# A change to a kernel

A Trainium2 kernel in raw Bass. Each change is traced through the code before it is run; then its result is given, and at the end why.

## The inputs

The reference program's inputs, by name, type and shape:

~~~text
x: float32 [64, 64, 128]
ctx_1024: float32 [64, 64, 128]
g_xattn: float32 [2]
g_ffn: float32 [2]
L0_xattn_Wq: float32 [128, 128]
L0_xattn_Wk: float32 [128, 128]
L0_xattn_Wv: float32 [128, 128]
L0_xattn_Wo: float32 [128, 128]
L0_ffn_ln1_w: float32 [2, 128]
L0_ffn_ln1_b: float32 [2, 128]
L0_ffn_ln2_w: float32 [2, 128]
L0_ffn_ln2_b: float32 [2, 128]
L0_ffn_wq: float32 [2, 128, 128]
L0_ffn_wk: float32 [2, 128, 128]
L0_ffn_wv: float32 [2, 128, 128]
L0_ffn_wo: float32 [2, 128, 128]
L0_ffn_bq: float32 [2, 128]
L0_ffn_bk: float32 [2, 128]
L0_ffn_bv: float32 [2, 128]
L0_ffn_bo: float32 [2, 128]
L0_ffn_gate_w: float32 [2, 128, 8]
L0_ffn_gate_b: float32 [2, 8]
L0_ffn_e_w1: float32 [2, 8, 128, 512]
L0_ffn_e_b1: float32 [2, 8, 512]
L0_ffn_e_w2: float32 [2, 8, 512, 128]
L0_ffn_e_b2: float32 [2, 8, 128]
L1_xattn_Wi_w: float32 [8, 384]
L1_xattn_Wi_b: float32 [8]
L1_xattn_Wf_w: float32 [8, 384]
L1_xattn_Wf_b: float32 [8]
L1_xattn_gn_w: float32 [128]
L1_xattn_gn_b: float32 [128]
L1_ffn_weight_int8: int8 [128, 128]
L1_ffn_weight_scale: float32 [128, 1]
L1_ffn_bias: float32 [128]
~~~

## The kernel

This version passes the check below. Parts that the changes do not touch are left out, as marked.

~~~python
from contextlib import ExitStack
import concourse.bass as bass
from concourse import mybir
P = 128
NSEQ, SEQ, D = 64, 64, 128
TOK = NSEQ * SEQ
NT = TOK // P
SPT = P // SEQ
HEADS, HD = 16, 8
MH, MHD = 8, 16
NE, DFF = 8, 512
CH = DFF // P
BLK = 512
NB = TOK // BLK
# ... lines 15 to 21 stand in the diff
CHT = NT // NCH
QW = QT * P
TURN = P
NTURN = (2 * TOK + (TURN - 1) * NE) // TURN
# ... lines 26 to 46 left out
def seen(eng, sem, value):
    if isinstance(value, int) and value <= 0:
        return
    eng.wait_ge(sem, value)
# ... lines 51 to 73 left out
def chained(eng, segments, hooks=(), n=NT, unroll=4):
# ... lines 75 to 78 left out
    def at(i):
# ... lines 80 to 108 left out
def build(nc, A, out):
    with ExitStack() as ctx:
        def sb(name, shape, dt=F32):
            return ctx.enter_context(nc.sbuf_tensor(name, shape, dt))
# ... lines 113 to 116 left out
        def tile(buf, t):
            return buf[:, bass.ds(t * P, P)]
# ... lines 119 to 121 left out
        inner, h_t = inner_all[:, 0:TOK], h_all[:, 0:TOK]
# ... lines 123 to 131 left out
        wg_t = sb("wg_t", [P, 2, 2 * MH])
# ... lines 133 to 136 left out
        rowb = sb("rowb", [P, 5 * D + 20])
        tg = sb("tg", [P, 4])
        coef = sb("coef", [P, 4])
# ... lines 140 to 149 stand in the diff
        block_ones = sb("block_ones", [P, P])
        block_tri = sb("block_tri", [P, P])
        delta = sb("delta", [P, MH, SEQ])
# ... lines 153 to 157 left out
        before = sb("before", [NSEQ, NSEQ])
# ... lines 159 to 173 left out
        xcts = sb("xcts", [P, 2, 2, P])
        xts, cts = xcts[:, :, 0, :], xcts[:, :, 1, :]
        ctx_in = sb("ctx_in", [P, 2, D])
# ... lines 177 to 184 stand in the diff
        rowmax = sb("rowmax", [P, 2, HEADS])
        work = sb("work", [P, 2 * CH * BLK])
        wraw = work[:, 2048:2560].rearrange("p (k d) -> p k d", k=4)
        hx = work[:, 0:2 * BLK].rearrange("p (b n) -> p b n", b=2)
        onehot_b = work[:, :].rearrange("p (b j n) -> p b j n", b=4, n=P)
        tw1s = work[:, 0:2 * DFF].rearrange("p (b n) -> p b n", b=2)
# ... lines 191 to 197 stand in the diff
        shifted = work[:, 0:2048].rearrange("p (b n) -> p b n", b=2)
        probs = work[:, 2048:4096].rearrange("p (b n) -> p b n", b=2)
        w1s = work[:, 0:2 * DFF].rearrange("p (b n) -> p b n", b=2)
# ... lines 201 to 205 left out
        recip = sb("recip", [P, 2, HEADS])
# ... lines 207 to 270 left out
        ps_s = psum("ps_s", 1024)
        ps_t = psum("ps_t", 1024)
# ... lines 273 to 275 left out
        ps_v = psum("ps_v", 512)
        x_d = nc.dram_tensor("x_rows", (TOK, D), F32, kind="Internal").ap()
        y_d = nc.dram_tensor("y_rows", (YROWS, D), F32, kind="Internal").ap()
        ps_s3 = ps_s[:, :].rearrange("p (r n) -> p r n", r=2)
        names = """weights_loaded b2b_loaded ffn_w_loaded pool_const setup_t setup_copied dve_setup
        bn_done stat_link vare_ready std_ready rstd_ready xn_ready xt_ready xts_ready ctx_used
        scores_begun proj_ready k_ready qk_ready kbd_ready vbd_ready scores_ready max_ready shifted_ready probs_ready
        pt_ready pts_ready yt_ready yts_ready o_ready recip_ready y_ready outp_ready x_updated bias_added
        pre_tr pre_sb logits_ps logits_sb route_link route_exp mask_ready rank_ps slot_link onehots_ready inv_used rows_known xa_stored turn_tr turn_x turn_w1 turn_w2 turn_hid turn_gelu turn_out turn_y first_added xg0_loaded xg1_loaded xg2_loaded xg3_loaded y0_stored y1_stored y2_stored y3_stored in0_loaded in1_loaded in2_loaded in3_loaded hmean_ready seqlog_ready
        place_ps place_link tables_ready w1s_ready w2s_ready hs_ready quad_hid quad_gelu quad_out quad_added
        rows_ps rows_added
        xg_tr cg_tr xg_sb cg_sb gates_ps gates_sb gate_link gexp_ready gln_ready
        csum_ps avec_ready adiag_ready a_ready d_ready ctil_ready qcopy_ready col_ready sum_ready cent_ready sqsum_ready gained negmd_ready emd_ready
# ... lines 289 to 291 left out
        S = {n: sem(n) for n in names.split()}
# ... lines 293 to 301 left out
        CH_CROSS, CH_EARLY, CH_LATE, CH_PRE0, CH_SELF1, CH_PRE1, CH_MLSTM, CH_NORM1 = range(8)
        AT_MEANS, AT_ROOT, AT_RSTD = NT - 2, NT - 1, NT
        AT_MEANS2, AT_ROOT2, AT_RSTD2 = NT + 7, NT + 8, NT + 9
        ATT = {"x": 0, 0: NT, 1: 2 * NT, "m": 3 * NT}
        TB = {"x": 0, 0: NT, 1: 2 * NT}
        UPD = {"x": 0, 0: NT, 1: 4 * NT, "m": 5 * NT}
# ... lines 308 to 336 left out
        for name, at in row_loads:
# ... lines 338 to 345 left out
        for name, at in (("g_xattn", R_G), ("g_ffn", R_G + 2)):
# ... lines 347 to 364 left out
        def _(sp):
# ... lines 366 to 369 left out
            def late_loads():
                for dst, src in small_loads:
                    sp.dma_start(dst, src).then_inc(S["late_loaded"], 16)
                sp.dma_start(b2b[:, :, :], A["L0_ffn_e_b2"][0:1, :, :].to_broadcast([P, NE, D])
                             ).then_inc(S["b2b_loaded"], 16)
            def ctx_load(base):
                def fn(t, par):
                    if isinstance(t, int) and t == 2:
                        late_loads()
                    seen(sp, S["ctx_used"], base + t - 1)
                    sp.dma_start(ctx_in[:, par, :], ctx_v[bass.ds(t, 1), :, :].rearrange("a p d -> p (a d)")
                                 ).then_inc(ctx_loaded[par], 16)
# ... lines 382 to 402 left out
            sp.wait_ge(S["x_updated"], UPD[0] + NT + 2 * NT)
# ... lines 404 to 421 left out
        def _(pool):
            n = [0]
            def fresh(ins):
                n[0] += 1
                ins.then_inc(S["pool_const"], 1)
                pool.wait_ge(S["pool_const"], n[0])
            def select(ap, pattern, base, mult, cmp=ALU.is_ge, fill=0.0):
                fresh(pool.affine_select(out=ap, in_=ap, compare_op=cmp, fill=fill, base=base,
                                         pattern=pattern, channel_multiplier=mult))
            fresh(pool.memset(ident[:, :], 0.0))
            select(ident[:, :], [[-1, P]], 0, 1, ALU.not_equal, 1.0)
            fresh(pool.memset(ones_row[:, :], 1.0))
            CONSTS.append(n[0])
            def head_mask(buf, hh, hd, width, rows_):
                for part_no in range(P // rows_):
                    part = buf[part_no * rows_:(part_no + 1) * rows_, :, :]
                    fresh(pool.memset(part, 1.0))
                    select(part, [[-hd, hh], [0, width]], 0, 1)
                    select(part, [[hd, hh], [0, width]], hd - 1, -1)
            fresh(pool.memset(vst[:, :, :, :, :, :], 0.0))
            for half in range(2):
# ... lines 443 to 452 stand in the diff
                    select(part, [[0, 8], [-1, SEQ]], 0, 1, ALU.is_ge, NEG)
                fresh(pool.memset(ones_b[:, :], 1.0))
                fresh(pool.memset(lower[:, :], 1.0))
                select(lower[:, :], [[1, P]], -1, -1)
                fresh(pool.iota(col_no[:, :], pattern=[[1, P]], base=0, channel_multiplier=0,
                                allow_small_or_imprecise_dtypes=True))
                fresh(pool.iota(turn_col[:, :], pattern=[[1, NTURN]], base=0, channel_multiplier=0,
                                allow_small_or_imprecise_dtypes=True))
                fresh(pool.iota(row_no[:, :], pattern=[[P, NT]], base=0, channel_multiplier=1,
                                allow_small_or_imprecise_dtypes=True))
                fresh(pool.iota(turn_no[:, :, :], pattern=[[1, NTURN], [0, NE]], base=0, channel_multiplier=0,
                                allow_small_or_imprecise_dtypes=True))
                fresh(pool.memset(sum_a[:, :, :], 0.0))
                fresh(pool.memset(sum_b[:, :, :], 0.0))
                fresh(pool.iota(iota8[:, :, :], pattern=[[0, NT], [1, NE]], base=0, channel_multiplier=0,
                                allow_small_or_imprecise_dtypes=True))
                fresh(pool.memset(upto_a[:, :], 0.0))
                fresh(pool.memset(upto_b[:, :], 0.0))
                CONSTS.append(n[0])
            def other_constants():
# ... lines 473 to 487 left out
                for half in range(2):
                    a, b = half * 64, (half + 1) * 64
                    fresh(pool.memset(block_ones[a:b, a:b], 1.0))
                    fresh(pool.memset(block_tri[a:b, a:b], 1.0))
                    select(block_tri[a:b, a:b], [[1, 64]], 0, -1)
                    select(delta[a:b, :, :], [[0, MH], [-1, SEQ]], 0, 1, ALU.not_equal, 1.0)
                fresh(pool.memset(before[:, :], 1.0))
                select(before[:, :], [[1, NSEQ]], -1, -1)
                fresh(pool.memset(ones_seq[:, :], 1.0))
                fresh(pool.iota(place_no[:, :], pattern=[[1, PLACES]], base=0, channel_multiplier=0,
                                allow_small_or_imprecise_dtypes=True))
                fresh(pool.iota(pair_no[:, :, :], pattern=[[1, NQUAD], [0, NE]], base=0, channel_multiplier=0,
                                allow_small_or_imprecise_dtypes=True))
                fresh(pool.iota(dump_col[:, :], pattern=[[0, NQUAD], [SEQ, QUAD]], base=TOK, channel_multiplier=0,
                                allow_small_or_imprecise_dtypes=True))
                fresh(pool.iota(col_off[:, :], pattern=[[0, NQUAD], [-SEQ, QUAD]], base=-TOK, channel_multiplier=SEQ,
                                allow_small_or_imprecise_dtypes=True))
                fresh(pool.memset(inner_all[:, TOK:TOK + QN], 0.0))
                fresh(pool.memset(h_all[:, TOK:TOK + QN], 0.0))
                CONSTS.append(n[0])
# ... lines 508 to 518 stand in the diff
                    if l == 0:
                        pool.wait_ge(S["inner_ready"], t + 1)
                    else:
                        pool.wait_ge(S["xn_ready"], SELF1 + t + 1)
                    pool.tensor_tensor(tile(inner, t), tile(inner, t), obias[:, l, :], ALU.add
                                       ).then_inc(S["bias_added"], 1)
                return fn
# ... lines 526 to 530 left out
            def fetch(t):
                for c, dst in enumerate((y_first, y_second)):
                    pool.indirect_dma_start(tile(dst, t), None, y_d, bass.IndirectOffsetOnAxis(slot_of[:, c, t:t + 1], 0)
                                            ).then_inc(in_loaded[t // (NT // 4)], 16)
            routing_constants()
            chained(pool, [[(2, kbd_step(ATT["x"])), None], [(2, kbd_step(ATT[0])), (4, bias_step(0))]])
# ... lines 537 to 560 left out
            pool.wait_ge(S["pre_sb"], 2 * NB)
            pipeline(pool, [(0, quad_rows), (1, second_weights)], NQUAD, 2)
            def query_copy(t, par):
                seen(pool, S["scores_ready"], ATT["m"] + t - 1)
                pool.tensor_copy(qts[:, par, :], h_t[:, bass.ds(t * P, P)]).then_inc(S["qcopy_ready"], 1)
# ... lines 566 to 580 left out
            pool.wait_ge(S["xg_sb"], NB)
# ... lines 582 to 597 left out
        def _(act):
            for dst, src in first_loads:
                act.dma_start(dst, src).then_inc(S["weights_loaded"], 16)
            k = [0]
            def copied(dst, src):
                k[0] += 1
                act.wait_ge(S["setup_t"], k[0])
                nc.scalar.copy(dst, src).then_inc(S["setup_copied"], 1)
# ... lines 606 to 609 left out
            def take_over(t):
# ... lines 611 to 615 left out
                for dst, src in moves.get(t, ()):
                    nc.scalar.copy(dst, src).then_inc(S["setup_copied"], 1)
            def evac_t(base, l, vk, both):
                def fn(t, par):
                    act.wait_ge(S["xt_ready"], TB[base] + t + 1)
                    if vk is None:
                        if isinstance(t, int):
                            take_over(t)
                        i = nc.scalar.copy(xcts[:, par, :, :].rearrange("p a k -> p (a k)"), ps_x[:, 0:2 * P])
                    else:
                        i = nc.scalar.activation(xts[:, par, :], ps_x[:, 0:P], ACT.Identity,
                                                 bias=vec(vk + 1, l), scale=vec(vk, l))
                    i.then_inc(S["xts_ready"], 1)
                return fn
            def evac_qkv(base, l):
                def fn(t, par, slot):
                    act.wait_ge(S["proj_ready"], ATT[base] + t + 1)
                    seen(act, S["scores_ready"], ATT[base] + t - 1)
                    dst = kts[:, par, :, :].rearrange("p s k -> p (s k)")
                    if l is None:
                        nc.scalar.copy(dst, ps_a[:, P:2 * P]).then_inc(S["k_ready"], 1)
                    else:
                        nc.scalar.activation(dst, ps_a[:, P:2 * P], ACT.Identity, bias=vec(5, l)
                                             ).then_inc(S["k_ready"], 1)
                    if l is None:
                        nc.scalar.copy(qts[:, par, :], ps_a[:, 0:P]).then_inc(S["qk_ready"], 1)
                    else:
                        nc.scalar.activation(qts[:, par, :], ps_a[:, 0:P], ACT.Identity, bias=vec(4, l)
                                             ).then_inc(S["qk_ready"], 1)
                    for g in range(2):
                        h_ = slice(64 * g, 64 * g + 64)
                        i = nc.scalar.copy(vst[h_, slot, :, :, g, 0:HD],
                                           ps_a[h_, 2 * P:3 * P].rearrange("p (s j d) -> p s j d", s=SPT, d=HD))
                    i.then_inc(S["vbd_ready"], 1)
                return fn
            def exp_step(base):
                def fn(t, par):
                    act.wait_ge(S["shifted_ready"], ATT[base] + t + 1)
                    nc.scalar.activation(probs[:, par, :], shifted[:, par, :], ACT.Exp, scale=HD ** -0.5
                                         ).then_inc(S["probs_ready"], 1)
                return fn
            def evac_pt(base):
                def fn(t, par):
                    act.wait_ge(S["pt_ready"], ATT[base] + t + 1)
                    nc.scalar.copy(probs_t[:, par, :], ps_t[:, :]).then_inc(S["pts_ready"], 1)
                return fn
            def evac_yt(base):
                def fn(t, par):
                    act.wait_ge(S["yt_ready"], ATT[base] + t + 1)
                    nc.scalar.copy(yts[:, par, :], ps_v[:, P:2 * P]).then_inc(S["yts_ready"], 1)
                return fn
            def inner_step(t, par):
                nc.scalar.activation(tile(inner, t), tile(x_res, t), ACT.Identity, bias=nbias[:, bass.ds(t, 1)],
                                     scale=rstd[:, bass.ds(t, 1)]).then_inc(S["inner_ready"], 1)
# ... lines 670 to 673 left out
            def pre_affine(g):
                act.wait_ge(S["pre_tr"], g + 1)
                seen(act, S["logits_ps"], g - 1)
                nc.scalar.activation(hx[:, g % 2, :], (ps_x, ps_a)[g % 2][:, :], ACT.Identity, bias=vec(3, 0),
                                     scale=vec(2, 0)).then_inc(S["pre_sb"], 1)
            def seq_affine(g):
                act.wait_ge(S["pre_tr"], NB + g + 1)
                nc.scalar.activation(h_t[:, g * BLK:(g + 1) * BLK], (ps_x, ps_a)[g % 2][:, :], ACT.Identity,
                                     bias=vec(3, 1), scale=vec(2, 1)).then_inc(S["pre_sb"], 1)
            def turn_affine(t, par):
                act.wait_ge(S["turn_tr"], t + 1)
                nc.scalar.activation(txs[:, par, :], (ps_x, ps_a)[par][:, 0:TURN], ACT.Identity, bias=vec(3, 0),
                                     scale=vec(2, 0)).then_inc(S["turn_x"], 1)
# ... lines 687 to 692 left out
            def row_std(k, a=0, b=NT, twice=False):
                act.wait_ge(S["vare_ready"], k + 1)
                n_ = 2 if twice else 1
                nc.scalar.activation(stds[:, 0:n_, a:b], vares[:, 0:n_, a:b], ACT.Sqrt).then_inc(S["std_ready"], 1)
# ... lines 697 to 710 left out
            row_std(CH_PRE1)
            for g in range(NB):
                seq_affine(g)
            route_exp(1, NSEQ, 1)
            def first_weights(t, par):
                seen(act, S["quad_hid"], t - 1)
                e = act.value_load(expert_of[0:1, bass.ds(t, 1)], min_val=0, max_val=NE - 1)
                nc.scalar.copy(w1s[:, par, :].unsqueeze(1), w1[:, bass.ds(e, 1), :])
# ... lines 719 to 721 left out
            def quad_gelu(t, par):
                act.wait_ge(S["quad_hid"], t + 1)
                seen(act, S["quad_out"], t - 1)
                for c in range(CH):
                    i = nc.scalar.activation(gels[:, par, c * QN:(c + 1) * QN], (ps_s, ps_t)[par][:, c * QN:(c + 1) * QN],
                                             ACT.Gelu, bias=b1s[:, par, c:c + 1])
                i.then_inc(S["quad_gelu"], 1)
# ... lines 729 to 738 stand in the diff
            nc.scalar.activation(gtmp[:, :, :], gtmp[:, :, :], ACT.Exp).then_inc(S["gexp_ready"], 1)
            act.wait_ge(S["gexp_ready"], 1)
            nc.scalar.activation(gtmp[:, :, :], gtmp[:, :, :], ACT.Ln, bias=1.0).then_inc(S["gln_ready"], 1)
            def keys(t, par):
                seen(act, S["scores_ready"], ATT["m"] + t - 1)
                for h in range(4):
                    i = nc.scalar.activation(km16[:, par, :, h, :], inner[:, bass.ds(t * P, P)].rearrange("p (s k) -> p s k", s=SPT),
                                             ACT.Copy, scale=kmask4[:, h, 0:1])
                i.then_inc(S["kbd_ready"], 1)
            def decay_exp(t, par):
                act.wait_ge(S["shifted_ready"], ATT["m"] + t + 1)
                seen(act, S["ctil_ready"], t - 1)
                nc.scalar.activation(probs[:, par, 0:512], shifted[:, par, 0:512], ACT.Exp).then_inc(S["d_ready"], 1)
            def evac_ctil(t, par):
                act.wait_ge(S["pt_ready"], ATT["m"] + t + 1)
                nc.scalar.copy(probs_t[:, par, 0:512], (ps_a, ps_x)[par][:, :]).then_inc(S["pts_ready"], 1)
            def copy_col(t, par):
                act.wait_ge(S["o_ready"], ATT["m"] + t + 1)
# ... lines 757 to 763 left out
            act.wait_ge(S["cg_sb"], NB)
            pipeline(act, [(8, copy_col), (9, square), (6, evac_ctil), (3, decay_exp), (2, keys)])
            act.wait_ge(S["negmd_ready"], 1)
            nc.scalar.activation(csum[:, :, :], csum[:, :, :], ACT.Exp, scale=-1.0).then_inc(S["emd_ready"], 1)
            act.wait_ge(S["gve_ready"], 1)
            nc.scalar.activation(gtmp[:, :, :], lsig[:, :, :], ACT.Sqrt, scale=1.0 / MHD).then_inc(S["gstd_ready"], 1)
            row_std(CH_NORM1)
            act.wait_ge(S["nbias_ready"], 3)
            for t in range(NT):
                nc.scalar.activation(tile(inner, t), tile(x_res, t), ACT.Identity, bias=nbias[:, t:t + 1],
                                     scale=rstd[:, t:t + 1]).then_inc(S["xn_ready"], 1)
# ... lines 775 to 787 left out
        def _(pe):
            pe.wait_ge(S["pool_const"], CONSTS[0])
            pe.wait_ge(S["weights_loaded"], 16 * len(first_loads))
            def mm(o, a, b, start=True, stop=True):
                return nc.tensor.matmul(o, a, b, start=start, stop=stop, skip_group_check=True)
# ... lines 793 to 795 left out
            mm(ps_v[:, 0:20], ones_row[:, :], rows[:, 512:532]).then_inc(S["setup_t"], 1)
            pe.wait_ge(S["setup_copied"], 2)
            def setup_piece(t):
                seat = ps_x[:, 2 * P:4 * P]
                if t == 3:
                    pe.wait_ge(S["dve_setup"], 2)
                    nc.tensor.transpose(seat[:, 0:78], vecs[:, :], ident[0:78, 0:78])
                    mm(seat[:, 80:96], wg_raw[:, 0, :], ident[0:16, 0:16])
                    mm(seat[:, 96:112], wg_raw[:, 1, :], ident[0:16, 0:16], True, False)
                    mm(seat[:, 96:112], wg_raw[:, 2, :], ident[0:16, 0:16], False, True)
                    nc.tensor.transpose(seat[:, P:2 * P], w8f[:, :], ident[:, :])
                elif t in (4, 5):
                    mm(seat, ones_row[:, :], rows[:, (t - 4) * 256:(t - 3) * 256])
                elif t == 6:
                    for l in range(LAYERS):
                        mm(seat[:, l * D:(l + 1) * D], vec(6, l).to_broadcast([P, P]), wself[:, l, 3, :], True, False)
                        mm(seat[:, l * D:(l + 1) * D], ones_row[:, :], rows[:, R_BO + l * D:R_BO + (l + 1) * D],
# ... lines 813 to 818 stand in the diff
            def transposes(base, nbase):
                def fn(t, par):
# ... lines 821 to 826 stand in the diff
                w = (lambda k: wx[:, k, :]) if l is None else (lambda k: wself[:, l, k, :])
                def fn(t, par):
                    pe.wait_ge(S["xts_ready"], TB[base] + t + 1)
                    src = xts[:, par, :] if l is not None else cts[:, par, :]
                    mm(ps_a[:, P:2 * P], w(1), src)
                    mm(ps_a[:, 0:P], w(0), xts[:, par, :])
                    wv = w(2).rearrange("p (j g d) -> p g j d", g=2, d=HD)
                    for s in range(SPT):
                        for g in range(2):
                            at = 2 * P + s * SEQ
                            i = mm(ps_a[64 * g:64 * g + 64, at:at + SEQ].rearrange("p (j d) -> p j d", d=HD),
# ... lines 838 to 859 stand in the diff
                    pe.wait_ge(S["probs_ready"], ATT[base] + t + 1)
                    for j in range(HEADS // 2):
                        i = nc.tensor.transpose(ps_t[:, j * P:(j + 1) * P], probs[:, par, j * P:(j + 1) * P], ident[:, :])
                    i.then_inc(S["pt_ready"], 1)
                return fn
            def weigh(base):
                def fn(t, par, slot):
                    pe.wait_ge(S["pts_ready"], ATT[base] + t + 1)
                    for j in range(HEADS // 2):
                        for s in range(SPT):
                            i = mm(ps_o[64 * s:64 * s + 64, j * 2 * (HD + 1):(j + 1) * 2 * (HD + 1)],
                                   probs_t[:, par, j * P + s * SEQ:j * P + (s + 1) * SEQ],
                                   vst[:, slot, s, j, :, :].rearrange("p g d -> p (g d)"))
                    i.then_inc(S["o_ready"], 1)
                return fn
            def transpose_y(base):
                def fn(t, par):
                    pe.wait_ge(S["y_ready"], ATT[base] + t + 1)
                    nc.tensor.transpose(ps_v[:, P:2 * P], y[:, par, :], ident[:, :]).then_inc(S["yt_ready"], 1)
                return fn
            def out_project(base, l):
                def fn(t, par):
                    pe.wait_ge(S["yts_ready"], ATT[base] + t + 1)
                    mm(ps_v[:, 0:D], yts[:, par, :], wx[:, 3, :] if l is None else wself[:, l, 3, :]
                       ).then_inc(S["outp_ready"], 1)
# ... lines 885 to 893 stand in the diff
                for q in range(SUB):
                    i = nc.tensor.transpose((ps_x, ps_a)[g % 2][:, q * P:(q + 1) * P], tile(h_t, g * SUB + q), ident[:, :])
                i.then_inc(S["pre_tr"], 1)
            def seq_transpose(g):
                pe.wait_ge(S["xn_ready"], PRE1 + (g + 1) * SUB)
                seen(pe, S["pre_sb"], NB + g - 1)
                for q in range(SUB):
# ... lines 901 to 903 left out
            def pre_logits(g):
                pe.wait_ge(S["pre_sb"], g + 1)
                for q in range(SUB):
                    t = g * SUB + q
                    i = mm(ps_o[:, t * NE:(t + 1) * NE], hx[:, g % 2, q * P:(q + 1) * P], gatew[:, 0, :])
                i.then_inc(S["logits_ps"], 1)
            def ranks():
# ... lines 911 to 913 left out
                mm(ps_x[:, 0:NT * NE], ones_b[:, :], m).then_inc(S["rank_ps"], 1)
# ... lines 915 to 951 left out
            pe.wait_ge(S["hmean_ready"], NB)
            mm(ps_a[0:NSEQ, 0:NE], hmean[:, :], gatew[:, 1, :]).then_inc(S["seqlog_ready"], 1)
            pe.wait_ge(S["route_link"], ROUTE_AT(1, ROUTE_COUNTS))
            mm(ps_a[0:NSEQ, 0:NE], before[:, :], counts[:, :])
            mm(ps_a[:, NE:2 * NE], ones_seq[:, :], counts[:, :]).then_inc(S["place_ps"], 1)
# ... lines 957 to 960 left out
            mm(ps_x[:, 2 * PLACES:2 * PLACES + NSEQ], b2w[:, :], cw_t[:, :]).then_inc(S["place_ps"], 1)
# ... lines 962 to 984 left out
            for b in range(NB):
                seen(pe, S["rows_added"], b - 1)
                for k in range(SUB):
                    c = (b * SUB + k) * P
                    i = nc.tensor.transpose(ps_s3[:, b % 2, k * P:(k + 1) * P], inner[:, c:c + P], ident[:, :])
                i.then_inc(S["rows_ps"], 1)
            def context_group(g):
                pe.wait_ge(ctx_loaded[g % 2], 8 * NT + 16 * (g // 2 + 1))
                seen(pe, S["cg_sb"], g - 1)
                for q in range(SUB):
                    i = nc.tensor.transpose((ps_o, ps_v)[g % 2][:, q * P:(q + 1) * P], ctx4[:, g % 2, q, :], ident[:, :])
                i.then_inc(S["cg_tr"], 1)
            def x_group(g):
                pe.wait_ge(S["xn_ready"], MLSTM + (g + 1) * SUB)
                seen(pe, S["xg_sb"], g - 1)
                for q in range(SUB):
# ... lines 1001 to 1011 stand in the diff
               rows[:, R_GI:R_GI + 16].unsqueeze(1).to_broadcast([1, NT, 16]), True, False)
# ... lines 1013 to 1021 stand in the diff
               ).then_inc(S["csum_ps"], 1)
            pe.wait_ge(S["avec_ready"], 1)
            def decay_step(t, par):
                pe.wait_ge(S["adiag_ready"], t + 1)
                seen(pe, S["shifted_ready"], ATT["m"] + t - 1)
                a = ps_t[:, par * 512:(par + 1) * 512]
                mm(a, identb[:, :], causal[:, :, :].rearrange("p a b -> p (a b)"), True, False)
                mm(a, block_ones[:, :], adiag[:, par, :, :].rearrange("p a b -> p (a b)"), False, True
                   ).then_inc(S["a_ready"], 1)
            def scores16(t, par):
                pe.wait_ge(S["qcopy_ready"], t + 1)
                pe.wait_ge(S["kbd_ready"], ATT["m"] + t + 1)
                seen(pe, S["ctil_ready"], t)
                pe.sem_inc(S["scores_begun"], 1)
                for s in range(SPT):
                    for r in range(2):
                        h_ = slice(64 * r, 64 * r + 64)
                        i = mm(ps_s3[64 * s:64 * s + 64, r, 0:4 * SEQ], qts[h_, par, s * SEQ:(s + 1) * SEQ],
                               km16[h_, par, s, :, :].rearrange("p h k -> p (h k)"))
                i.then_inc(S["scores_ready"], 1)
# ... lines 1042 to 1048 left out
            def weigh16(t, par):
                pe.wait_ge(S["pts_ready"], ATT["m"] + t + 1)
# ... lines 1051 to 1063 left out
            mm(ps_v[:, 0:1], ones_row[:, :], am1[:, 0:1]).then_inc(S["scale_ps"], 1)
# ... lines 1065 to 1079 left out
        def _(dve):
            V = nc.vector
            def sums_step(src, need=None, base=0):
                def sums(t, par):
                    if need:
                        dve.wait_ge(S[need], base + t + 1)
                    V.bn_stats(stats[:, bass.ds(t, 1), :].rearrange("p a s -> p (a s)"), tile(src, t)
                               ).then_inc(S["bn_done"], 1)
                return sums
# ... lines 1089 to 1118 left out
            def norm_step(src, base, tb, scale):
                def fn(t, par):
                    if isinstance(t, int):
                        seen(dve, S["xt_ready"], TB[tb] + t - 1)
                    V.tensor_scalar(xn[:, par, :], tile(src, t), mean[:, bass.ds(t, 1)], scale[:, bass.ds(t, 1)],
                                    ALU.subtract, ALU.mult).then_inc(S["xn_ready"], 1)
                return fn
            def shift_step(base):
                def fn(t, par):
                    dve.wait_ge(S["scores_ready"], ATT[base] + t + 1)
                    s3 = ps_s[:, :].rearrange("p (h k) -> p h k", k=SEQ)
                    V.tensor_reduce(rowmax[:, par, :], s3, AXX, ALU.max).then_inc(S["max_ready"], 1)
                    dve.wait_ge(S["max_ready"], ATT[base] + t + 1)
                    V.tensor_tensor(shifted[:, par, :].rearrange("p (h k) -> p h k", k=SEQ), s3,
                                    rowmax[:, par, :].unsqueeze(2).to_broadcast([P, HEADS, SEQ]), ALU.subtract
                                    ).then_inc(S["shifted_ready"], 1)
                return fn
            def y_step(base):
                def fn(t, par):
                    dve.wait_ge(S["o_ready"], ATT[base] + t + 1)
                    o3_ = ps_o[:, 0:HEADS * (HD + 1)].rearrange("p (h d) -> p h d", h=HEADS)
                    V.reciprocal(recip[:, par, :].unsqueeze(2), o3_[:, :, HD:HD + 1]).then_inc(S["recip_ready"], 1)
                    dve.wait_ge(S["recip_ready"], ATT[base] + t + 1)
                    V.tensor_tensor(y[:, par, :].rearrange("p (h d) -> p h d", h=HEADS), o3_[:, :, 0:HD],
                                    recip[:, par, :].unsqueeze(2).to_broadcast([P, HEADS, HD]), ALU.mult
                                    ).then_inc(S["y_ready"], 1)
                return fn
            def add_step(base, dst, scale):
                def fn(t, par):
                    dve.wait_ge(S["outp_ready"], ATT[base] + t + 1)
                    if base != "x":
                        dve.wait_ge(S["bias_added"], base * NT + t + 1)
                    V.scalar_tensor_tensor(tile(dst, t), ps_v[:, 0:D], scale, tile(dst, t), ALU.mult, ALU.add
# ... lines 1152 to 1160 stand in the diff
                    k[0] += 1
                    i.then_inc(S["route_link"], 1)
                    dve.wait_ge(S["route_link"], k[0])
                r = slice(0, rows_)
                lg, c1, c2 = logits[r, 0:n, :], cw[r, 0:n, :], oneh[r, 0:n, :]
                def wide(v):
                    return v[r, 0:n].unsqueeze(2).to_broadcast([rows_, n, NE])
# ... lines 1168 to 1196 left out
            def seq_norm(g):
                if g >= 2:
                    dve.wait_ge(S["pre_tr"], NB + g - 1)
# ... lines 1200 to 1203 left out
            def seq_sum(g):
                dve.wait_ge(S["pre_sb"], NB + g + 1)
# ... lines 1206 to 1208 left out
            def top_step():
                dve.wait_ge(S["logits_ps"], NB)
# ... lines 1211 to 1260 left out
            def turn_weights(t, par, slot_):
# ... lines 1262 to 1267 left out
                V.tensor_copy(tw1s[:, par, :].unsqueeze(1), w1[:, bass.ds(e, 1), :]).then_inc(S["turn_w1"], 1)
# ... lines 1269 to 1275 left out
            def combine(t):
                V.scalar_tensor_tensor(tile(inner, t), tile(y_first, t), tw1[:, t:t + 1], tile(inner, t),
                                       ALU.mult, ALU.add).then_inc(S["x_updated"], 1)
            def combine_second(t):
                dve.wait_ge(S["x_updated"], UPD[0] + NT + 2 * (t // 4 * 4) + min(4, NT - t // 4 * 4) + t % 4)
                V.scalar_tensor_tensor(tile(inner, t), tile(y_second, t), tw2[:, t:t + 1], tile(inner, t),
                                       ALU.mult, ALU.add).then_inc(S["x_updated"], 1)
# ... lines 1283 to 1300 left out
            dve.wait_ge(S["x_updated"], UPD[0] + NT)
# ... lines 1302 to 1318 left out
            for q in range(0, NT, 4):
# ... lines 1320 to 1324 left out
                for t in range(q, q + 4):
                    dve.wait_ge(S["x_updated"], UPD[0] + NT + 2 * q + 4 + t - q + 1)
# ... lines 1327 to 1329 left out
            dve.wait_ge(S["x_updated"], UPD[1] + NT)
# ... lines 1331 to 1398 left out
            dve.wait_ge(S["rows_added"], NB)
# ... lines 1400 to 1407 left out
            def m_bias(g):
                dve.wait_ge(S["xn_ready"], MLSTM + (g + 1) * SUB)
# ... lines 1410 to 1419 left out
            V.tensor_copy(gates[:, :, :].rearrange("p t n -> p (t n)"), ps_t[:, 0:NT * 16]).then_inc(S["gates_sb"], 1)
# ... lines 1421 to 1430 left out
            def decay_shift(t, par):
                dve.wait_ge(S["a_ready"], t + 1)
                a3 = ps_t[:, par * 512:(par + 1) * 512].rearrange("p (h k) -> p h k", k=SEQ)
                V.tensor_reduce(maxes[:, bass.ds(t, 1), :].rearrange("p a h -> p (a h)"), a3, AXX, ALU.max
                                ).then_inc(S["max_ready"], 1)
                dve.wait_ge(S["max_ready"], ATT["m"] + t + 1)
                seen(dve, S["d_ready"], t - 1)
                V.tensor_tensor(shifted[:, par, 0:512].rearrange("p (h k) -> p h k", k=SEQ), a3,
                                maxes[:, bass.ds(t, 1), :].rearrange("p a h -> p (a h)").unsqueeze(2).to_broadcast([P, MH, SEQ]),
                                ALU.subtract).then_inc(S["shifted_ready"], 1)
            def ctil_step(t, par):
                dve.wait_ge(S["d_ready"], t + 1)
                dve.wait_ge(S["scores_ready"], ATT["m"] + t + 1)
# ... lines 1444 to 1461 left out
            def head_norms():
# ... lines 1463 to 1469 left out
                dve.wait_ge(S["shifted_ready"], ATT["m"] + NT)
# ... lines 1471 to 1485 left out
                dve.wait_ge(S["xb_ready"], NB)
                w = CHUNK * D
                for q in range(NCHUNK):
# ... lines 1489 to 1491 left out
                    V.tensor_tensor(x_res[:, q * w:(q + 1) * w], x_res[:, q * w:(q + 1) * w], h_t[:, q * w:(q + 1) * w], ALU.add
                                    ).then_inc(S["x_updated"], 1)
            head_norms()
            dve.wait_ge(S["x_updated"], UPD["m"] + NCHUNK)
# ... lines 1496 to 1499 left out
            for q in range(NCH):
                dve.wait_ge(S["xn_ready"], NORM1 + (q + 1) * CHT)
                part = inner[:, q * CHT * D:(q + 1) * CHT * D]
                V.tensor_reduce(ends[:, 0, q:q + 1], part, AXX, ALU.min).then_inc(S["fin_link"], 1)
                V.tensor_reduce(ends[:, 1, q:q + 1], part, AXX, ALU.max).then_inc(S["fin_link"], 1)
# ... lines 1505 to 1554 left out
~~~

## The check

Each version is built for the chip and then run in the instruction-level simulator with its race detector on. The run must end, and the outputs must be finite and agree with the reference within bounds. A version can fail by a data race, a semaphore race, a deadlock, NaN or inf, wrong values, a read of memory that it has not written, or a refusal by the build. The simulator fills memory that was never written with NaN and refuses most reads of bytes that still belong to an earlier tile. The race detector takes semaphore waits and drains, with what follows from them, as order. Queue order serves between TensorE's matmuls and transposes, except in the row-tile case below; on another engine it does not order a compute instruction's write after an earlier compute instruction's read, whatever the distance. It also counts as data races, when nothing orders them, two engines on one PSUM bank and 32-partition quadrant, reads included; two matmuls from different row tiles of one tiling mode into one bank and quadrant; and two Pool instructions in which different Q7 cores both read or both write the same 16 partitions, the cores being counted from each operand's start partition. A wait on an engine's compute instruction covers its earlier compute instructions. Most reads of SBUF or PSUM bytes last written under another tensor's name are refused, padding included.

## Change 1, to the kernel above

~~~diff
--- before.py
+++ after.py
@@ -15,7 +15,8 @@
 SUB = BLK // P
 LAYERS = 2
 L_SCORES, L_WEIGH, L_OUT = 4, 5, 6
-KM_HEADS = 8
+GROUPS = 4
+HPG = HEADS // GROUPS
 VBUFS = 4
 QT = 2
 NCH = 4
@@ -140,10 +141,12 @@
         b2b = sb("b2b", [P, NE, D])
         ident = sb("ident", [P, P])
         identb = sb("identb", [P, P], BF16)
+        ident_seqs = sb("ident_seqs", [P, SPT, SEQ], BF16)
+        zeros_b = sb("zeros_b", [P, P], BF16)
         ones_row = sb("ones_row", [1, P])
         lower = sb("lower", [P, P], BF16)
         ones_b = sb("ones_b", [P, P], BF16)
-        kmask = sb("kmask", [P, 8, SEQ])
+        kmask = sb("kmask", [P, HPG, SEQ])
         kmask4 = sb("kmask4", [P, 4, SEQ])
         vmask16 = sb("vmask16", [P, SPT * MH, MHD])
         causal = sb("causal", [P, 8, SEQ], BF16)
@@ -177,8 +180,8 @@
         ctx_dup = sb("ctx_dup", [P, 2, SPT, D])
         qts = sb("qts", [P, 2, P])
         kts = sb("kts", [P, 2, SPT, SEQ])
-        kbd = sb("kbd", [P, 2, 8, P])
-        km = kbd[:, :, :, :].rearrange("p b a n -> p b (a n)").rearrange("p b (s h k) -> p b s h k", s=SPT, h=8)
+        kbd = sb("kbd", [P, 2, HPG, P])
+        km = kbd[:, :, :, :].rearrange("p b a n -> p b (a n)").rearrange("p b (s h k) -> p b s h k", s=SPT, h=HPG)
         vst = sb("vst", [P, VBUFS, SPT, HEADS // 2, 2, HD + 1])
         obias = sb("obias", [P, LAYERS, D])
         vbd16 = sb("vbd16", [P, 2, SPT, MH, MHD + 1])
@@ -191,7 +194,7 @@
         tw2s = work[:, 2 * DFF:6 * DFF].rearrange("p (b n) -> p b n", b=4)
         xw = work[:, 0:2 * BLK].rearrange("p (b n) -> p b n", b=2)
         ctx4 = work[:, 2 * BLK:4 * BLK].rearrange("p (b a d) -> p b a d", b=2, a=SUB)
-        km16 = kbd[:, :, 0:4, :].rearrange("p b a n -> p b (a n)").rearrange("p b (s h k) -> p b s h k", s=SPT, h=4)
+        km16 = kbd[:, :, :, :].rearrange("p b a n -> p b (a n)").rearrange("p b (s h k) -> p b s h k", s=SPT, h=4)
         txs = work[:, 6 * DFF:6 * DFF + 2 * TURN].rearrange("p (b n) -> p b n", b=2)
         ty = work[:, 7 * DFF:7 * DFF + XBUFS * D].rearrange("p (b n) -> p b n", b=XBUFS)
         y_first, y_second = h_all[:, 0:TOK], w12[:, 0:TOK]
@@ -443,10 +446,15 @@
                 for slot in range(VBUFS):
                     fresh(pool.memset(vst[half * 64:(half + 1) * 64, slot, :, :, half, HD:HD + 1], 1.0))
             CONSTS.append(n[0])
-            head_mask(kmask, KM_HEADS, HD, SEQ, KM_HEADS * HD)
+            head_mask(kmask, HPG, HD, SEQ, HPG * HD)
             def routing_constants():
                 fresh(pool.memset(identb[:, :], 0.0))
                 select(identb[:, :], [[-1, P]], 0, 1, ALU.not_equal, 1.0)
+                fresh(pool.memset(zeros_b[:, :], 0.0))
+                fresh(pool.memset(ident_seqs[:, :, :], 0.0))
+                for half in range(2):
+                    part = ident_seqs[half * 64:(half + 1) * 64, :, :]
+                    select(part, [[0, SPT], [-1, SEQ]], 0, 1, ALU.not_equal, 1.0)
                 fresh(pool.memset(causal[:, :, :], 0.0))
                 for half in range(2):
                     part = causal[half * 64:(half + 1) * 64, :, :]
@@ -508,11 +516,10 @@
             def kbd_step(base):
                 def fn(t, par):
                     pool.wait_ge(S["qk_ready"], base + t + 1)
-                    for g in range(SPT):
-                        i = pool.tensor_tensor(km[:, par, g, :, :],
-                                               kts[:, par, g:g + 1, :].to_broadcast([P, 8, SEQ]),
-                                               kmask[:, :, :], ALU.mult)
-                    i.then_inc(S["kbd_ready"], 1)
+                    pool.tensor_tensor(km[:, par, :, :, :],
+                                       kts[:, par, :, :].unsqueeze(2).to_broadcast([P, SPT, HPG, SEQ]),
+                                       kmask[:, :, :].unsqueeze(1).to_broadcast([P, SPT, HPG, SEQ]), ALU.mult
+                                       ).then_inc(S["kbd_ready"], 1)
                 return fn
             def bias_step(l):
                 def fn(t, par):
@@ -729,10 +736,11 @@
             act.wait_ge(S["ffn_w_loaded"], 16 * 4)
             act.wait_ge(S["tables_ready"], 1)
             pipeline(act, [(2, quad_gelu), (0, first_weights)], NQUAD, 2)
-            row_std(CH_MLSTM)
             for g in range(NB):
                 act.wait_ge(S["cg_tr"], g + 1)
                 nc.scalar.copy(inner[:, g * BLK:(g + 1) * BLK], (ps_o, ps_v)[g % 2][:, :]).then_inc(S["cg_sb"], 1)
+            row_std(CH_MLSTM)
+            for g in range(NB):
                 act.wait_ge(S["xg_tr"], g + 1)
                 nc.scalar.copy(h_t[:, g * BLK:(g + 1) * BLK], (ps_x, ps_a)[g % 2][:, :]).then_inc(S["xg_sb"], 1)
             act.wait_ge(S["gate_link"], 1)
@@ -813,6 +821,7 @@
                            False, True)
             def ctx_transpose(base):
                 def fn(t, par):
+                    seen(pe, S["xts_ready"], TB[base] + t)
                     pe.wait_ge(ctx_loaded[par], arrived(t, par, 16))
                     nc.tensor.transpose(ps_x[:, P:2 * P], ctx_in[:, par, :], ident[:, :]).then_inc(S["ctx_used"], 1)
                 return fn
@@ -821,6 +830,8 @@
                     if base == "x" and isinstance(t, int):
                         setup_piece(t)
                     pe.wait_ge(S["xn_ready"], nbase + t + 1)
+                    if base != "x":
+                        pe.wait_ge(S["xts_ready"], TB[base] + t)
                     nc.tensor.transpose(ps_x[:, 0:P], xn[:, par, :], ident[:, :]).then_inc(S["xt_ready"], 1)
                 return fn
             def project(base, l):
@@ -838,22 +849,30 @@
                                    src[:, s * SEQ:(s + 1) * SEQ], wv[:, g, :, :])
                     i.then_inc(S["proj_ready"], 1)
                 return fn
+            def score_products(t, par, turned, masked):
+                for u in range(GROUPS):
+                    q, r, at = (u + turned) % SPT, u // 2, u % 2 * HPG * SEQ
+                    h_ = slice(32 * u, 32 * u + 32)
+                    i = mm(ps_s3[64 * q:64 * q + 64, r, at:at + HPG * SEQ], qts[h_, par, q * SEQ:(q + 1) * SEQ],
+                           km[h_, par, q, :, :].rearrange("p h k -> p (h k)"), not masked, True)
+                return i
             def scores(base, masked):
                 def fn(t, par):
                     pe.wait_ge(S["kbd_ready"], ATT[base] + t + 1)
                     seen(pe, S["shifted_ready"], ATT[base] + t)
                     pe.sem_inc(S["scores_begun"], 1)
-                    for s in range(SPT if masked else 0):
-                        for r in range(2):
-                            h_ = slice(64 * r, 64 * r + 64)
-                            mm(ps_s3[64 * s:64 * s + 64, r, :], identb[h_, h_],
-                               causal[h_, :, :].rearrange("p a b -> p (a b)"), True, False)
-                    for s in range(SPT):
-                        for r in range(2):
-                            h_ = slice(64 * r, 64 * r + 64)
-                            i = mm(ps_s3[64 * s:64 * s + 64, r, :], qts[h_, par, s * SEQ:(s + 1) * SEQ],
-                                   km[h_, par, s, :, :].rearrange("p h k -> p (h k)"), not masked, True)
-                    i.then_inc(S["scores_ready"], 1)
+                    for r in range(2 if masked else 0):
+                        h_ = slice(64 * r, 64 * r + 64)
+                        mm(ps_s3[:, r, :], ident_seqs[h_, :, :].rearrange("p s q -> p (s q)"),
+                           causal[h_, :, :].rearrange("p a b -> p (a b)"), True, False)
+                    score_products(t, par, 0, masked)
+                return fn
+            def other_scores(base, masked):
+                def fn(t, par):
+                    if isinstance(t, int) and t + L_SCORES - 1 >= NT and base != "x":
+                        mm(ps_s3[:, 0, 0:1], zeros_b[:, :], zeros_b[:, 0:1], False, False)
+                    pe.sem_inc(S["scores_begun"], 1)
+                    score_products(t, par, 1, masked).then_inc(S["scores_ready"], 1)
                 return fn
             def transpose_probs(base):
                 def fn(t, par):
@@ -885,9 +904,10 @@
                 return fn
             def attention(base, l, nbase):
                 return [(L_SCORES, scores(base, l is not None)),
+                        (1, ctx_transpose(base)) if l is None else None, (1, transposes(base, nbase)),
+                        (L_SCORES, other_scores(base, l is not None)),
                         (L_OUT, transpose_y(base)), (L_WEIGH, transpose_probs(base)),
-                        (2, project(base, l)), (1, ctx_transpose(base)) if l is None else None,
-                        (1, transposes(base, nbase)), (L_OUT, out_project(base, l)), (L_WEIGH, weigh(base), VBUFS)]
+                        (2, project(base, l)), (L_OUT, out_project(base, l)), (L_WEIGH, weigh(base), VBUFS)]
             def pre_transpose(g):
                 pe.wait_ge(S["xn_ready"], PRE0 + (g + 1) * SUB)
                 seen(pe, S["pre_sb"], g - 1)
@@ -1001,11 +1021,13 @@
                     i = nc.tensor.transpose((ps_x, ps_a)[g % 2][:, q * P:(q + 1) * P], xw[:, g % 2, q * P:(q + 1) * P],
                                             ident[:, :])
                 i.then_inc(S["xg_tr"], 1)
-            def gates_group(g):
+            def context_gates(g):
                 pe.wait_ge(S["cg_sb"], g + 1)
+                for t in range(g * SUB, (g + 1) * SUB):
+                    mm(ps_t[:, t * 16:(t + 1) * 16], tile(inner, t), wg_t[:, 1, :], False, False)
+            def x_gates(g):
                 pe.wait_ge(S["xg_sb"], g + 1)
                 for t in range(g * SUB, (g + 1) * SUB):
-                    mm(ps_t[:, t * 16:(t + 1) * 16], tile(inner, t), wg_t[:, 1, :], False, False)
                     i = mm(ps_t[:, t * 16:(t + 1) * 16], tile(h_t, t), wg_t[:, 0, :], False, True)
                 return i
             mm(ps_t[:, 0:NT * 16].rearrange("p (t n) -> p t n", n=16), ones_row[:, :],
@@ -1013,9 +1035,13 @@
             for g in range(NB + 1):
                 if g < NB:
                     context_group(g)
+                if g:
+                    context_gates(g - 1)
+            for g in range(NB + 1):
+                if g < NB:
                     x_group(g)
                 if g:
-                    i = gates_group(g - 1)
+                    i = x_gates(g - 1)
             i.then_inc(S["gates_ps"], 1)
             pe.wait_ge(S["gate_link"], 2)
             mm(ps_v[:, 0:NT * MH], block_tri[:, :], lsig[:, :, :].rearrange("p t h -> p (t h)")
@@ -1152,9 +1178,9 @@
                                            ).then_inc(S["x_updated"], 1)
                 return fn
             def attention(base, src, dst, nbase, norm, scale):
-                return [(L_OUT, y_step(base)), (1, norm_step(src, nbase, base, norm)),
-                        (L_SCORES, shift_step(base)), (L_OUT + 1, sums_step(dst, "x_updated", UPD[base])),
-                        (L_OUT, add_step(base, dst, scale))]
+                return [(L_OUT, y_step(base)), (L_SCORES, shift_step(base)),
+                        (L_OUT + 1, sums_step(dst, "x_updated", UPD[base])), (L_OUT, add_step(base, dst, scale)),
+                        (0, norm_step(src, nbase, base, norm))]
             def best_two(rows_, n, l):
                 k = [ROUTE_AT(l, 0)]
                 def link(i):
~~~

### Trace

1. Hunks in order.
 - Constants: `GROUPS = 4`, `HPG = HEADS // GROUPS` = 4; `KM_HEADS` goes.
 - Buffers: `ident_seqs` and `zeros_b` (bf16, 256 bytes each per partition) are new; `kmask` becomes [P,4,64]; `kbd` becomes [P,2,4,128]; `km` and `km16` are re-viewed.
 - Pool: `head_mask` with 32-row parts, two new constants, and one `tensor_tensor` per tile in `kbd_step`.
 - ACT: the `cg` copies move ahead of `row_std(CH_MLSTM)`.
 - PE: waits on `xts_ready` in both transposes; `score_products` in 32-row groups; `other_scores`; new stage order; gate matmuls split into context and x loops.
 - DVE: `norm_step` goes from lag 1 to lag 0, last in the list.

2. Space and shapes. `kbd` loses 4096 bytes and `kmask` 1024; 512 are added. Per parity, `kbd` holds 4*128 = 512 values = 2*4*64, so `km` fits, and `km16` covers the same 512.

3. Does the mask still match the heads? `head_mask(kmask, HPG, HD, SEQ, 32)` sets h = p//8 in each 32-row part. Group u writes bank u//2, columns `u % 2 * 256`, so local head h lands on head 4u+h, whose rows are 32u+8h. The old map, rows 64r+8h to head 8r+h, is the same. Starts 0/32/64/96 are legal tile positions.

4. `kbd_step` operands: output [P,2,4,64], `kts` with steps (64,0,1), `kmask` with steps (0,64,1). Each is three free dims, in SBUF, all 128 partitions, so each core keeps its own 16. `kbd_ready` still rises by 1 per tile.

5. `ident_seqs`: the select keeps 0 except where p - q = 0 in each 64-row half, so `ident_seqs[h_]` [64,128] copies causal row q to partitions q and 64+q. One matmul fills all 128 partitions and 512 columns of bank r. It and `zeros_b` are written in `routing_constants()`, before the Pool chain; masked scores wait `kbd_ready` from later Pool instructions, each `fresh` being waited. First read is covered.

6. Accumulation bits. Masked: causal with start=True sets bits on the whole bank, then products with start=False add once per column range. Unmasked: pass 1 u=0 writes bank 0, partitions 0-63, columns 0:256; pass 2 u=1 writes columns 256:512 there with start=True. The Trainium skill's PSUM page says `first_mm` clears bits, not data, so the first half survives. The zero matmul adds 0 on column 0, where causal set the bit.

7. Row-tile conflicts. Pass 1: u=0 bank 0 partitions 0-63; u=1 bank 0 partitions 64-127; u=2 and u=3 likewise in bank 1. Disjoint. Pass 2 swaps: u=1 meets pass 1's u=0 area from another row tile. What separates them? The list places `ctx_transpose` and `transposes`, full 128-row instructions that need every row group, between the two stages. The causal matmuls use rows 0-63 for bank 0 and 64-127 for bank 1, the same rows as the groups that follow them.

8. Is a separator always there? Scores of tile t run at tick t+4, transposes of tile t+3 in that tick. For t=0 tile 3; for a middle t, present; for t ≥ NT-3, none. Bases 0 and 1 then issue the zero matmul. For "x", NT-3 at tick NT+1 needs base 0's tile 0 at lag 1, which is that tick if the segments are contiguous. The body of `chained` is left out, but the lists carry `None` placeholders to keep positions aligned between segments, which fits a walk by position. The next tile's first pass waits `shifted_ready`, which follows `scores_ready`.

9. `ps_x` reuse. The transposes now precede `project`, whose `xts_ready` wait used to protect `ps_x`. `ctx_transpose` has `seen(pe, S["xts_ready"], TB[base] + t)`; base 0 tile 0 waits NT, all "x" evacuations. Setup pieces come after that wait too.

10. `xcts` reuse. `evac_t(t)` overwrites parity of t-2 after `xt_ready` t+1. `project(t-2)` ran at PE tick t, `transposes(t)` at t+1, so it is earlier on PE and covered; matmuls complete in order. `ps_a`: `project(i-2)` relies on `xts_ready` covering `evac_qkv(i-3)`, an ACT order this change leaves alone.

11. Deadlock through the earlier wait? PE tick i wants `xts_ready` of tile i-2, whose transpose is in PE tick i-1. If ACT evacuates it at lag 1, nothing of tick i is needed. The ACT list is left out, so this rests on an unseen line; no printed line makes a cycle.

12. `norm_step` at lag 0. Dynamic t has no `xt_ready` wait: does xn(i) overwrite xn(i-2) too early? Earlier in that DVE tick `shift_step` waits `scores_ready` of tile i-4, incremented in `other_scores`, after `transposes(i-1)` of the same PE tick. That covers it. PE tick i needs xn(i-1), from DVE tick i-1: no cycle.

13. Is rstd ready for base 0 tile 0 at tick NT, with `AT_RSTD = NT`? Only if hooks precede the stages. `sums_step` of the last tile is at lag 7, tick NT+6, and `AT_MEANS2 = NT + 7`, which agrees with hooks running first. The hook code is left out.

14. `scores_begun` now rises twice per attention tile; no printed line waits on it. Left-out lines could.

15. mLSTM gates. Context gates need only `cg_sb`; ACT copies all `cg` first, then `row_std`, then `xg`, matching PE's loop order. The early write of `inner` follows `cg_tr`, which lies after the `rows_ps` transposes of `inner` on PE. The bias matmul starts the one `ps_t` bank of 512 columns; both gate loops use start=False, and `gates_ps` is on the last x matmul.

16. Weighing. No printed line leads to a failure. The riskiest new access is pass 2 writing banks that other row tiles wrote in pass 1; the transposes between the stages, and `mm(ps_s3[:, 0, 0:1], zeros_b...` at the tail, close it. A data race there or a deadlock over the unseen ACT order remain the likeliest ways to be wrong. The forecast is a pass.

Verdict before the run: it passes the check (chance of passing: 73 in 100).

### Result

The version failed with a data race.

~~~text
PsumBankConflict: PSUM bank conflict (core 0): PE WRITE(ps_s) and the earlier PE WRITE(ps_s) both use PSUM bank 0, partitions 64-95, and nothing orders them: the earlier instruction is PE instruction #25 and engine PE is only synchronized with PE instructions through #23. PSUM collision: two Tensor Engine matmuls from different row tiles (stationary operands at SBUF partitions 32 and 0, tiling mode 32x64) write the same PSUM bank quadrant (partitions 64-127 and 64-127) without ordering. The PE array runs different row tiles of one tiling mode concurrently; on trn2 this is NRT error 1004 (PSUM_COLLISION) at 4 or more fp32 columns per matmul and silently wrong sums at 1-2 columns.
Prior Instruction I-3656 :  PE Matmult out=[dt.float32@ps_s_set+65792:[[1024, 64], [1, 256]]] in=[dt.float32@kbd_set+33024:[[1024, 32], [1, 256]], dt.float32@qts_set+8256:[[256, 32], [1, 64]]] start_tensor_calc=True stop_tensor_calc=True tile_size=(32, 64) tile_position=(32, 64) 
Current Instruction I-3671 :  PE Matmult out=[dt.float32@ps_s_set+65536:[[1024, 64], [1, 256]]] in=[dt.float32@kbd_set+256:[[1024, 32], [1, 256]], dt.float32@qts_set+64:[[256, 32], [1, 64]]] start_tensor_calc=True stop_tensor_calc=True tile_size=(32, 64) tile_position=(0, 64) 
~~~

## Trying a fix

The current write, at ps_s 65536 from kbd 256, is group u=0, q=1 of pass 2; the prior, at 65792 from kbd 33024 (partition 32), is u=1, q=1 of pass 1. Both are tile 0 of "x" in bank 0, partitions 64-127. The fifteen numbers from I-3656 to I-3671 fit the printed instructions of tick 4, both transposes and setup piece 3 included. So step 7's separator was present and did not order the row tiles: PE is known only through #23, likely the last projection before pass 1 (#24, #25). The line that sets it off is `score_products(t, par, 1, masked)`, which waits for nothing. Pass 2 needs a semaphore wait on pass 1's last matmul, in every tile; the tail's zero matmul is the same slip.

~~~diff
--- before.py
+++ after.py
@@ -143,5 +143,4 @@
         identb = sb("identb", [P, P], BF16)
         ident_seqs = sb("ident_seqs", [P, SPT, SEQ], BF16)
-        zeros_b = sb("zeros_b", [P, P], BF16)
         ones_row = sb("ones_row", [1, P])
         lower = sb("lower", [P, P], BF16)
@@ -283,5 +282,5 @@
         names = """weights_loaded b2b_loaded ffn_w_loaded pool_const setup_t setup_copied dve_setup
         bn_done stat_link vare_ready std_ready rstd_ready xn_ready xt_ready xts_ready ctx_used
-        scores_begun proj_ready k_ready qk_ready kbd_ready vbd_ready scores_ready max_ready shifted_ready probs_ready
+        scores_begun half_scores proj_ready k_ready qk_ready kbd_ready vbd_ready scores_ready max_ready shifted_ready probs_ready
         pt_ready pts_ready yt_ready yts_ready o_ready recip_ready y_ready outp_ready x_updated bias_added
         pre_tr pre_sb logits_ps logits_sb route_link route_exp mask_ready rank_ps slot_link onehots_ready inv_used rows_known xa_stored turn_tr turn_x turn_w1 turn_w2 turn_hid turn_gelu turn_out turn_y first_added xg0_loaded xg1_loaded xg2_loaded xg3_loaded y0_stored y1_stored y2_stored y3_stored in0_loaded in1_loaded in2_loaded in3_loaded hmean_ready seqlog_ready
@@ -451,5 +450,4 @@
                 fresh(pool.memset(identb[:, :], 0.0))
                 select(identb[:, :], [[-1, P]], 0, 1, ALU.not_equal, 1.0)
-                fresh(pool.memset(zeros_b[:, :], 0.0))
                 fresh(pool.memset(ident_seqs[:, :, :], 0.0))
                 for half in range(2):
@@ -866,10 +864,9 @@
                         mm(ps_s3[:, r, :], ident_seqs[h_, :, :].rearrange("p s q -> p (s q)"),
                            causal[h_, :, :].rearrange("p a b -> p (a b)"), True, False)
-                    score_products(t, par, 0, masked)
+                    score_products(t, par, 0, masked).then_inc(S["half_scores"], 1)
                 return fn
             def other_scores(base, masked):
                 def fn(t, par):
-                    if isinstance(t, int) and t + L_SCORES - 1 >= NT and base != "x":
-                        mm(ps_s3[:, 0, 0:1], zeros_b[:, :], zeros_b[:, 0:1], False, False)
+                    pe.wait_ge(S["half_scores"], ATT[base] + t + 1)
                     pe.sem_inc(S["scores_begun"], 1)
                     score_products(t, par, 1, masked).then_inc(S["scores_ready"], 1)
~~~

The wait on `half_scores` covers all four products of pass 1 before pass 2 starts, and the next tile's pass 1 already waits `shifted_ready`. The count rises once per tile and follows `ATT`, and each increment follows the previous wait, so neither a deadlock nor a semaphore race arises from it. The zero matmul and its buffer lose their purpose and go. One more semaphore is needed. The unseen ACT order and hooks could still hide a second fault. Chance of passing: 82 in 100.

The patched version passed the check.

The run confirms that a wait on pass 1's last matmul clears the reported fault under this check; the patched version was not run on a chip. The patch cures it. It keeps the 32-row groups and the two passes, and drops the zero matmul with `zeros_b`. That "step 7's separator was present" assumes one number per printed wait and an order of stages in `chained`, whose body is left out. The attribution of #23 stays likely.

## Why change 1 failed

The check's rule decides: queue order serves TensorE except between matmuls from different row tiles of one tiling mode into one bank and quadrant, and the transposes between the passes are neither a wait nor a drain. In the `scores` stage before the change, bank r received matmuls only from the 64 rows of half r, so no second row tile met them there.

The Trainium skill's PSUM page makes separating row tiles in one bank software's job. Whether intervening 128-row transposes keep them apart on a chip was not run.

The trace in hindsight. Step 7 found the conflict, through the mirror of the reported pair (second-pass u=1 over first-pass u=0), then closed it with "full 128-row instructions that need every row group". That turned queue position behind transposes into order between different row tiles, without testing it against the check. The printed `other_scores` has a `pe.sem_inc` but no `wait_ge`, and no wait printed between the passes follows from the first pass's products; that absence showed the fault before the run.

Step 8 then asked whether a separator was always present, and counted the zero matmul as one. It is no wait either, and the patched version deletes it. Step 16 repeated the claim that these instructions close the conflict. Its sentence "No printed line leads to a failure" was therefore false, although it did name a data race there among the likeliest ways to be wrong.

The byte counts of step 2 and the bit clearing of step 6 hold on recount. The patched version leaves alone the earlier `xts_ready` waits and the `norm_step` at lag 0 that steps 9 to 12 accepted.

To carry over. When a change makes matmuls from different row tiles of one tiling mode write one PSUM bank and quadrant, look for a semaphore wait that follows from the earlier matmul's completion, or a drain; under this check, full-array instructions placed between them are not order.
